# Two-layer compressed interaction network with gathered embeddings and an MLP

A Trainium2 kernel in raw Bass, and a series of changes to it. Each change is traced through the code, then its result is given.

The kernel gathers 32 field embeddings for 512 batch rows and works through 32 groups, each of 128 rows by four embedding dimensions. For each group GpSimd stages rows and tail products, TensorE transposes them into bank 0, ScalarE copies them to SBUF, and the sync engine writes the rows to `turned_x` in DRAM and loads them back as `x_own` and shifted `pairs`. VectorE multiplies these, and TensorE accumulates tails and pairs in bank 1 for the first layer. Its ReLU, split into `c1_hi` and `c1_lo`, is multiplied with `w1` into six rotating banks, whose results ScalarE, VectorE and GpSimd scale by field values and sum, before a final MLP in two parts. Each engine runs its own stream, and cumulative semaphore counts alone order the engines against each other.

## The inputs

The reference program's inputs, by name, type and shape:

~~~text
dense_ctx: float32 [512, 16]
ids: int32 [512, 32]
tbl_0: float32 [1250, 32]
tbl_1: float32 [12500, 32]
tbl_2: float32 [125000, 32]
tbl_3: float32 [12500, 32]
tbl_4: float32 [125000, 32]
tbl_5: float32 [12500, 32]
tbl_6: float32 [12500, 32]
tbl_7: float32 [1000, 32]
tbl_8: float32 [1000, 32]
tbl_9: float32 [12500, 32]
tbl_10: float32 [1000, 32]
tbl_11: float32 [125000, 32]
tbl_12: float32 [125000, 32]
tbl_13: float32 [12500, 32]
tbl_14: float32 [125000, 32]
tbl_15: float32 [125000, 32]
tbl_16: float32 [1000, 32]
tbl_17: float32 [1000, 32]
tbl_18: float32 [12500, 32]
tbl_19: float32 [1000, 32]
tbl_20: float32 [125000, 32]
tbl_21: float32 [1250, 32]
tbl_22: float32 [1000, 32]
tbl_23: float32 [1000, 32]
tbl_24: float32 [1250, 32]
tbl_25: float32 [1250, 32]
tbl_26: float32 [1250, 32]
tbl_27: float32 [1250, 32]
tbl_28: float32 [1000, 32]
tbl_29: float32 [1250, 32]
tbl_30: float32 [1250, 32]
tbl_31: float32 [1000, 32]
W_top1: float32 [272, 512]
b_top1: float32 [512]
W_top2: float32 [512, 256]
b_top2: float32 [256]
W_top3: float32 [256, 1]
L0_rec_filter_0: float32 [1, 1024, 128]
L0_rec_filter_1: float32 [1, 4096, 128]
~~~

## The kernel

This version passes the check below.

~~~python
from contextlib import ExitStack
import numpy as np
import concourse.bass as bass
from concourse import mybir
BATCH, FIELDS, DIM, MAPS = 512, 32, 32, 128
DENSE, HID1, HID2 = 16, 512, 256
P = 128
TILES = BATCH // P
D_GROUP = 4
GROUPS_TILE = DIM // D_GROUP
GROUPS = TILES * GROUPS_TILE
CHUNKS = GROUPS * D_GROUP
SHIFTS = FIELDS // 2
TAIL = FIELDS // 2
KQ = SHIFTS * FIELDS // P
BANK = 512
H_BANK = BANK // MAPS
HQ = FIELDS // H_BANK
TAIL_ROWS = 4 * TAIL
ACT_BANKS = (0, 2, 4, 6)
DVE_BANKS = tuple(hq for hq in range(HQ) if hq not in ACT_BANKS)
ACT_C, DVE_C = len(ACT_BANKS), len(DVE_BANKS)
ACT_N, DVE_N = D_GROUP * ACT_C, D_GROUP * DVE_C
ACT_RING, DVE_RING, PROD_RING = 2, 4, 2 * ACT_C
STT_N = DVE_N * H_BANK
SUM_N = 2 * D_GROUP
assert ACT_C == 4 and ACT_N % ACT_RING == 0 and DVE_N % DVE_RING == 0 and ACT_N % PROD_RING == 0
TURN_AT = (2, 7)
EVACUATE_AT = (3, 0)
PAIRS_AT = {(0, 3): 0, (0, 5): 1, (0, 7): 2, (1, 3): 3}
LOADS = 2 * (P // FIELDS)
L1_AT = {(1, 1): 0, (1, 5): 1, (2, 1): 2, (2, 5): 3, (2, 7): 4}
HIGH_AT, LOW_AT = (3, 0), (3, 1)
BLOCKS = 4
F_BLOCK = FIELDS // BLOCKS
GATHER_CHUNKS = 22
EARLY = slice(0, TILES - 1)
LATE = slice(TILES - 1, TILES)
def mlp_part(tiles):
    return 0 if tiles == EARLY else 1
def cin_tower(nc, dense, ids, tables, w_top1, b_top1, w_top2, b_top2, w_top3, w0_a, w0_b, w1, out):
    f32, f32r, i32 = mybir.dt.float32, mybir.dt.float32r, mybir.dt.int32
    ALU, ACT = mybir.AluOpType, mybir.ActivationFunctionType
    with ExitStack() as ctx:
        def sb(name, shape, dt=f32):
            return ctx.enter_context(nc.sbuf_tensor("sb_" + name, shape, dt))
        def sem(name):
            return ctx.enter_context(nc.semaphore(name))
        ids_sb = sb("ids", [P, TILES, FIELDS], i32)
        ids_next = sb("ids_next", [P, FIELDS], i32)
        rows_next = sb("rows_next", [P, FIELDS, DIM])
        emb = sb("emb", [P, DIM, FIELDS])
        xs = sb("xs", [P, 2, D_GROUP, FIELDS])
        tail_raw = sb("tail_raw", [P, D_GROUP, TAIL])
        tails = sb("tails", [P, 2, D_GROUP * TAIL_ROWS], f32r)
        tails_t = sb("tails_t", [P, 2 * P], f32r)
        x_rows = sb("x_rows", [P, 2, P])
        x_t = sb("x_t", [P, P])
        x_own = sb("x_own", [P, D_GROUP * P])
        pairs = sb("pairs", [P, KQ, D_GROUP * P])
        w0m = sb("w0m", [P, KQ, MAPS])
        w0m_b = sb("w0m_b", [P, KQ, MAPS])
        w0t = sb("w0t", [P, MAPS])
        w0t_b = sb("w0t_b", [P, MAPS])
        w0t_hi = sb("w0t_hi", [P, MAPS], f32r)
        w0t_r = sb("w0t_r", [P, 2, MAPS], f32r)
        ident = sb("ident", [P, P])
        ident_r = sb("ident_r", [P, P], f32r)
        c1_hi = sb("c1_hi", [P, 2, D_GROUP * P], f32r)
        c1_lo = sb("c1_lo", [P, 2, D_GROUP * P], f32r)
        w1_raw = sb("w1_raw", [P, FIELDS, MAPS])
        w1_hi = sb("w1_hi", [P, FIELDS * MAPS], f32r)
        w1_lo = sb("w1_lo", [P, FIELDS * MAPS], f32r)
        prod = sb("prod", [P, PROD_RING, BANK])
        gpair = sb("gpair", [P, 2 * BANK])
        gsum = sb("gsum", [P, D_GROUP, BANK])
        gfold = sb("gfold", [P, D_GROUP, BANK // 2])
        acc = sb("acc", [P, 2, D_GROUP, 2 * MAPS])
        c2 = sb("c2", [P, D_GROUP, MAPS])
        s1 = sb("s1", [P, TILES, D_GROUP * P])
        s2 = sb("s2", [P, TILES, D_GROUP * MAPS])
        wt1 = sb("wt1", [P, 2, HID1])
        wt1_d = sb("wt1_d", [DENSE, HID1])
        wt2 = sb("wt2", [P, HID1 // P, HID2])
        wt3 = sb("wt3", [P, HID2 // P])
        bt1 = sb("bt1", [P, HID1 // P])
        bt2 = sb("bt2", [P, HID2 // P])
        dense_sb = sb("dense", [P, TILES, DENSE])
        dense_t = sb("dense_t", [DENSE, BATCH])
        f1 = sb("f1", [P, BATCH])
        f2b = sb("f2b", [P, TILES, MAPS])
        f2 = sb("f2", [P, BATCH])
        s_half = sb("s_half", [P, 2, TILES, 2 * P])
        h1 = sb("h1", [P, HID1 // P, BATCH])
        h2 = sb("h2", [P, HID2 // P, BATCH])
        y_sb = sb("y", [1, BATCH])
        banks = [ctx.enter_context(nc.psum_tensor(f"bank{i}", [P, BANK], f32)) for i in range(8)]
        ps_turn, ps_c1 = banks[0], banks[1]
        ps_act, ps_dve = banks[2:2 + ACT_RING], banks[2 + ACT_RING:]
        ids_in, w0_in, w1_in, mlp_in = map(sem, ("ids_in", "w0_in", "w1_in", "mlp_in"))
        sums_zeroed = sem("sums_zeroed")
        ids_staged, emb_first, emb_ready, settled = map(sem, ("ids_staged", "emb_first", "emb_ready", "settled"))
        gathered = [sem(f"gathered_{i}") for i in range(BLOCKS)]
        ident_steps, ident_ready, w0_steps, w1_hi_ready, w1_lo_ready = map(sem, ("ident_steps", "ident_ready", "w0_steps", "w1_hi_ready", "w1_lo_ready"))
        xs_ready, row_steps, pairs_ready, tail_used = map(sem, ("xs_ready", "row_steps", "pairs_ready", "tail_used"))
        turned, evacuated, l1_done = map(sem, ("turned", "evacuated", "l1_done"))
        written, spread, sp_settled = map(sem, ("written", "spread", "sp_settled"))
        hi_ready, lo_ready, c1_free = map(sem, ("hi_ready", "lo_ready", "c1_free"))
        act_full, dve_full, products, stt_done = map(sem, ("act_full", "dve_full", "products", "stt_done"))
        sums, folded, final_steps = map(sem, ("sums", "folded", "final_steps"))
        mlp_fold, mlp_turned, mlp_copied = map(sem, ("mlp_fold", "mlp_turned", "mlp_copied"))
        h1_full, h1_ready, h2_full, h2_ready = map(sem, ("h1_full", "h1_ready", "h2_full", "h2_ready"))
        y_full, y_ready, stored = map(sem, ("y_full", "y_ready", "stored"))
        ROW_STEPS = 4
        W0_DMAS, MLP_DMAS = 4, 7
        turned_x = nc.dram_tensor("turned_x", (2, 2 * FIELDS, D_GROUP * P), f32).ap()
        block = ctx.enter_context(nc.Block())
        @block.sync
        def _(sp):
            sp.dma_start(ids_sb[:, :, :], ids.rearrange("(t p) f -> p t f", p=P)).then_inc(ids_in, 16)
            sp.dma_start(w1_raw[:, :, :], w1.rearrange("(h m) n -> m h n", m=MAPS)).then_inc(w1_in, 16)
            sp.dma_start(wt1[:, :, :], w_top1[0:2 * P, :].rearrange("(k p) n -> p k n", p=P)).then_inc(mlp_in, 16)
            sp.dma_start(wt1_d[:, :], w_top1[2 * P:2 * P + DENSE, :]).then_inc(mlp_in, 16)
            sp.dma_start(wt2[:, :, :], w_top2.rearrange("(k p) n -> p k n", p=P)).then_inc(mlp_in, 16)
            sp.dma_start(wt3[:, :], w_top3.rearrange("(k p) o -> p (k o)", p=P),
                         allow_slow_non_contiguous=True).then_inc(mlp_in, 16)
            sp.dma_start(bt1[:, :], b_top1.rearrange("(k p) -> p k", p=P),
                         allow_slow_non_contiguous=True).then_inc(mlp_in, 16)
            sp.dma_start(bt2[:, :], b_top2.rearrange("(k p) -> p k", p=P),
                         allow_slow_non_contiguous=True).then_inc(mlp_in, 16)
            sp.dma_start(dense_sb[:, :, :], dense.rearrange("(t p) f -> p t f", p=P)).then_inc(mlp_in, 16)
            def spread_rows(n, parity):
                slot, row = turned_x[parity], D_GROUP * P
                if not isinstance(n, int) or n >= 2:
                    sp.wait_ge(spread, 16 * LOADS * (n - 1))
                    sp.sem_inc(sp_settled, 1)
                sp.wait_ge(evacuated, 2 * n + 1)
                sp.sem_inc(sp_settled, 1)
                for half in range(2):
                    dst = bass.AP(slot.tensor, slot.offset + half * FIELDS * row, [[P, D_GROUP], [row, FIELDS], [1, P]])
                    sp.dma_start(dst, x_t[:, :]).then_inc(written, 16)
                sp.wait_ge(written, 32 * (n + 1))
                sp.sem_inc(sp_settled, 1)
                if not isinstance(n, int) or n >= 1:
                    sp.wait_ge(pairs_ready, KQ * n)
                    sp.sem_inc(sp_settled, 1)
                for a in range(P // FIELDS):
                    sp.dma_start(x_own[a * FIELDS:(a + 1) * FIELDS, :], slot[0:FIELDS, :]).then_inc(spread, 16)
                if not isinstance(n, int) or n >= 1:
                    sp.wait_ge(l1_done, n)
                    sp.sem_inc(sp_settled, 1)
                for a in range(P // FIELDS):
                    src = bass.AP(slot.tensor, slot.offset + a * row, [[row, FIELDS], [P // FIELDS * row, KQ], [1, row]])
                    sp.dma_start(pairs[a * FIELDS:(a + 1) * FIELDS, :, :], src).then_inc(spread, 16)
            spread_rows(0, 0)
            spread_rows(1, 1)
            with sp.Fori(1, GROUPS // 2) as i:
                spread_rows(2 * i, 0)
                spread_rows(2 * i + 1, 1)
            sp.wait_ge(y_ready, 2)
            sp.dma_start(out.rearrange("b o -> o b"), y_sb[:, :]).then_inc(stored, 16)
            sp.wait_ge(stored, 16)
        @block.gpsimd
        def _(pool):
            def wait(semaphore, value):
                if not isinstance(value, int) or value > 0:
                    pool.wait_ge(semaphore, value)
            def settle():
                pool.sem_inc(settled, 1)
            def gather(src_ids, f):
                nc.gpsimd.indirect_dma_start(
                    out=rows_next[:, f, :], out_offset=None, in_=tables[f],
                    in_offset=bass.IndirectOffsetOnAxis(ap=src_ids, axis=0)).then_inc(gathered[f // F_BLOCK], 16)
            def switch_tile(t):
                for block_sem in gathered:
                    pool.wait_ge(block_sem, 16 * F_BLOCK * (t + 1))
                pool.wait_ge(xs_ready, GROUPS_TILE * t)
                pool.wait_ge(row_steps, ROW_STEPS * GROUPS_TILE * t)
                settle()
                nc.gpsimd.tensor_copy(emb[:, :, :], rows_next[:, :, :].rearrange("p f d -> p d f")).then_inc(emb_ready, 1)
                pool.wait_ge(emb_ready, t)
                settle()
            def stage_rows(n, parity, d0):
                x = emb[:, d0:d0 + D_GROUP, :]
                twice = lambda ap: ap.unsqueeze(2).to_broadcast([P, D_GROUP, 2, TAIL])
                x_a, x_b = twice(x[:, :, 0:TAIL]), twice(x[:, :, TAIL:2 * TAIL])
                slots = tails[:, parity, :].rearrange("p (d a s h) -> p d a s h", d=D_GROUP, a=2, s=2)
                wait(row_steps, ROW_STEPS * n)
                settle()
                nc.gpsimd.tensor_copy(x_rows[:, parity, :].rearrange("p (d f) -> p d f", d=D_GROUP), x).then_inc(row_steps, 1)
                nc.gpsimd.tensor_tensor(out=tail_raw[:, :, :], in0=x[:, :, 0:TAIL], in1=x[:, :, TAIL:2 * TAIL],
                                        op=ALU.mult).then_inc(row_steps, 1)
                nc.gpsimd.tensor_tensor(out=slots[:, :, :, 0, :], in0=x_a, in1=x_b, op=ALU.mult).then_inc(row_steps, 1)
                pool.wait_ge(row_steps, ROW_STEPS * n + 3)
                nc.gpsimd.tensor_tensor(out=slots[:, :, :, 1, :], in0=twice(tail_raw[:, :, :]),
                                        in1=slots[:, :, :, 0, :].bitcast(f32), op=ALU.subtract).then_inc(row_steps, 1)
            def stage_scalars(d0, parity):
                nc.gpsimd.tensor_copy(xs[:, parity, :, :], emb[:, d0:d0 + D_GROUP, 0:FIELDS]).then_inc(xs_ready, 1)
            def add_products(g, c):
                wait(sums, SUM_N * g + 2 * c)
                if c == 0:
                    wait(folded, g)
                pool.wait_ge(products, ACT_N * g + ACT_C * (c + 1))
                both = prod[:, (c % 2) * ACT_C:(c % 2 + 1) * ACT_C, :].rearrange("p k n -> p (k n)")
                nc.gpsimd.tensor_tensor(out=gpair[:, :], in0=both[:, 0:2 * BANK], in1=both[:, 2 * BANK:4 * BANK],
                                        op=ALU.add).then_inc(sums, 1)
                pool.wait_ge(sums, SUM_N * g + 2 * c + 1)
                nc.gpsimd.tensor_tensor(out=gsum[:, c, :], in0=gpair[:, 0:BANK], in1=gpair[:, BANK:2 * BANK],
                                        op=ALU.add).then_inc(sums, 1)
            def fold(g):
                pool.wait_ge(sums, SUM_N * (g + 1))
                wait(final_steps, 3 * g)
                nc.gpsimd.tensor_tensor(out=gfold[:, :, :], in0=gsum[:, :, 0:BANK // 2], in1=gsum[:, :, BANK // 2:BANK],
                                        op=ALU.add).then_inc(folded, 1)
            nc.gpsimd.memset(ident[:, :], 0.0).then_inc(ident_steps, 1)
            pool.wait_ge(ident_steps, 1)
            nc.gpsimd.affine_select(out=ident[:, :], in_=ident[:, :], compare_op=ALU.not_equal, fill=1.0, base=0,
                                    pattern=[[-1, P]], channel_multiplier=1).then_inc(ident_steps, 1)
            pool.wait_ge(ids_in, 16)
            for f in range(FIELDS):
                gather(ids_sb[:, 0, f:f + 1], f)
            pool.wait_ge(emb_first, BLOCKS)
            stage_rows(0, 0, 0)
            stage_scalars(0, 0)
            stage_rows(1, 1, D_GROUP)
            def batch_tile(t, last):
                for j in range(GROUPS_TILE):
                    g = GROUPS_TILE * t + j
                    for c in range(D_GROUP):
                        q = D_GROUP * j + c
                        if not last:
                            if q == 0:
                                nc.gpsimd.tensor_copy(ids_next[:, :], ids_sb[:, t + 1, :]).then_inc(ids_staged, 1)
                                pool.wait_ge(ids_staged, t + 1)
                                settle()
                            if q < GATHER_CHUNKS:
                                for f in range(q * FIELDS // GATHER_CHUNKS, (q + 1) * FIELDS // GATHER_CHUNKS):
                                    gather(ids_next[:, f:f + 1], f)
                        if c == 1 and not (last and j == GROUPS_TILE - 1):
                            wait(products, ACT_N * g)
                            wait(stt_done, STT_N * g)
                            settle()
                            stage_scalars(D_GROUP * ((j + 1) % GROUPS_TILE), (j + 1) % 2)
                        if c == 1 and not (last and j >= GROUPS_TILE - 2):
                            if j == GROUPS_TILE - 2:
                                switch_tile(t + 1)
                            pool.wait_ge(turned, g + 1)
                            stage_rows(g + 2, j % 2, D_GROUP * ((j + 2) % GROUPS_TILE))
                        add_products(g, c)
                    fold(g)
            batch_tile(0, False)
            with pool.Fori(1, TILES - 1) as t:
                batch_tile(t, False)
            batch_tile(TILES - 1, True)
        @block.tensor
        def _(pe):
            def turn(n, parity):
                pe.wait_ge(row_steps, ROW_STEPS * (n + 1))
                if not isinstance(n, int) or n >= 1:
                    pe.wait_ge(evacuated, 2 * n)
                nc.tensor.transpose(ps_turn[:, 0:P], x_rows[:, parity, :], ident[:, :])
                for j in range(2):
                    last = nc.tensor.transpose(ps_turn[:, (j + 1) * P:(j + 2) * P].bitcast(f32r),
                                               tails[:, parity, j * P:(j + 1) * P], ident_r[:, :])
                last.then_inc(turned, 1)
            def layer1(n, step):
                if step == 0:
                    pe.wait_ge(evacuated, 2 * n + 2)
                    if not isinstance(n, int) or n >= 1:
                        pe.wait_ge(c1_free, n)
                    by_parity = ps_c1[:, :].rearrange("p (j s b) -> p s j b", s=2, b=P)
                    for s in range(2):
                        last = nc.tensor.matmul(by_parity[:, s], w0t_r[:, s, :], tails_t[:, :], start=s == 0, stop=False)
                    last.then_inc(tail_used, 1)
                else:
                    kq = step - 1
                    pe.wait_ge(pairs_ready, KQ * n + step)
                    last = nc.tensor.matmul(ps_c1[:, :], w0m[:, kq, :], pairs[:, kq, :], start=False, stop=step == KQ)
                    if step == KQ:
                        last.then_inc(l1_done, 1)
            def group(g, parity, first=False, before_last=False, last=False):
                pe.wait_ge(hi_ready, g + 1)
                pe.wait_ge(lo_ready, g + 1)
                for c in range(D_GROUP):
                    hi, lo = (x[:, parity, c * P:(c + 1) * P] for x in (c1_hi, c1_lo))
                    for hq in range(HQ):
                        if last and (c, hq) == (3, 0):
                            turn_features(EARLY)
                        if (c, hq) == TURN_AT and not (last or before_last):
                            turn(g + 2, parity)
                        if not last:
                            if (c, hq) in L1_AT:
                                layer1(g + 1, L1_AT[c, hq])
                        if hq in ACT_BANKS:
                            k = ACT_C * c + ACT_BANKS.index(hq)
                            if not (first and k < ACT_RING):
                                pe.wait_ge(products, ACT_N * g + k + 1 - ACT_RING)
                            bank, full = ps_act[k % ACT_RING], act_full
                        else:
                            k = DVE_C * c + DVE_BANKS.index(hq)
                            if not (first and k < DVE_RING):
                                pe.wait_ge(stt_done, STT_N * g + H_BANK * (k + 1 - DVE_RING))
                            bank, full = ps_dve[k % DVE_RING], dve_full
                        cols = slice(hq * BANK, (hq + 1) * BANK)
                        nc.tensor.matmul(bank[:, :], hi, w1_hi[:, cols], start=True, stop=False)
                        nc.tensor.matmul(bank[:, :], hi, w1_lo[:, cols], start=False, stop=False)
                        nc.tensor.matmul(bank[:, :], lo, w1_hi[:, cols], start=False, stop=True).then_inc(full, 1)
            def turn_features(tiles):
                part = mlp_part(tiles)
                if part == 0:
                    pe.wait_ge(mlp_in, 16 * MLP_DMAS)
                else:
                    pe.wait_ge(h2_ready, HID2 // P)
                for i, t in enumerate(range(tiles.start, tiles.stop)):
                    last = nc.tensor.transpose(ps_turn[0:DENSE, i * P:(i + 1) * P], dense_sb[:, t, :], ident[:, :])
                last.then_inc(mlp_turned, 1)
                pe.wait_ge(mlp_fold, 4 * (part + 1))
                for i, t in enumerate(range(tiles.start, tiles.stop)):
                    last = nc.tensor.transpose(ps_c1[:, i * P:(i + 1) * P], f2b[:, t, :], ident[:, :])
                last.then_inc(mlp_turned, 1)
            def mlp(tiles):
                part, cols = mlp_part(tiles), slice(tiles.start * P, tiles.stop * P)
                n = cols.stop - cols.start
                pe.wait_ge(mlp_copied, 2 * (part + 1))
                for m in range(HID1 // P):
                    if m == 2:
                        pe.wait_ge(products, ACT_N * GROUPS)
                    if m == 2 and part:
                        pe.wait_ge(y_ready, part)
                    maps, bank = slice(m * P, (m + 1) * P), banks[m]
                    nc.tensor.matmul(bank[:, 0:n], wt1[:, 0, maps], f1[:, cols], start=True, stop=False)
                    nc.tensor.matmul(bank[:, 0:n], wt1[:, 1, maps], f2[:, cols], start=False, stop=False)
                    nc.tensor.matmul(bank[:, 0:n], wt1_d[:, maps], dense_t[:, cols], start=False, stop=True).then_inc(h1_full, 1)
                for m in range(HID2 // P):
                    for k in range(HID1 // P):
                        if m == 0:
                            pe.wait_ge(h1_ready, HID1 // P * part + max(k, 1) + 1)
                        last = nc.tensor.matmul(banks[m][:, 0:n], wt2[:, k, m * P:(m + 1) * P], h1[:, k, cols],
                                                start=k == 0, stop=k == HID1 // P - 1)
                    last.then_inc(h2_full, 1)
                for k in range(HID2 // P):
                    pe.wait_ge(h2_ready, HID2 // P * part + k + 1)
                    last = nc.tensor.matmul(banks[2][0:1, 0:n], wt3[:, k:k + 1], h2[:, k, cols], start=k == 0, stop=k == HID2 // P - 1)
                last.then_inc(y_full, 1)
            pe.wait_ge(ident_steps, 2)
            pe.wait_ge(ident_ready, 1)
            turn(0, 0)
            turn(1, 1)
            pe.wait_ge(w0_steps, 7)
            for step in range(KQ + 1):
                layer1(0, step)
            pe.wait_ge(w1_hi_ready, 1)
            pe.wait_ge(w1_lo_ready, 1)
            group(0, 0, first=True)
            with pe.Fori(0, (GROUPS - 2) // 2 - 1) as i:
                group(2 * i + 1, 1)
                group(2 * i + 2, 0)
            group(GROUPS - 3, 1)
            group(GROUPS - 2, 0, before_last=True)
            group(GROUPS - 1, 1, last=True)
            mlp(EARLY)
            turn_features(LATE)
            mlp(LATE)
        @block.scalar
        def _(act):
            for src, dst in (w0_a, w0m), (w0_b, w0m_b):
                act.dma_start(dst[:, :, :], src[0:KQ * P, :].rearrange("(k p) n -> p k n", p=P)).then_inc(w0_in, 16)
            for src, dst in (w0_a, w0t), (w0_b, w0t_b):
                repeated = bass.AP(src.tensor, src.offset + KQ * P * MAPS, [[0, P // TAIL], [MAPS, TAIL], [1, MAPS]])
                act.dma_start(dst[:, :], repeated).then_inc(w0_in, 16)
            act.wait_ge(w1_in, 16)
            nc.scalar.activation(w1_hi[:, :], w1_raw[:, :, :].rearrange("p h n -> p (h n)"), ACT.Copy).then_inc(w1_hi_ready, 1)
            def evacuate(n):
                later = not isinstance(n, int) or n >= 1
                act.wait_ge(turned, n + 1)
                if later:
                    act.wait_ge(written, 32 * n)
                nc.scalar.activation(x_t[:, :], ps_turn[:, 0:P], ACT.Copy).then_inc(evacuated, 1)
                if later:
                    act.wait_ge(tail_used, n)
                nc.scalar.activation(tails_t[:, :], ps_turn[:, P:3 * P], ACT.Copy).then_inc(evacuated, 1)
            def high_part(n, parity):
                act.wait_ge(l1_done, n + 1)
                nc.scalar.activation(c1_hi[:, parity, :], ps_c1[:, :], ACT.Relu).then_inc(hi_ready, 1)
            def group(g, parity, first=False, before_last=False, last=False):
                act.wait_ge(xs_ready, g + 1)
                for c in range(D_GROUP):
                    for hq in range(HQ):
                        if (c, hq) == EVACUATE_AT and not (last or before_last):
                            evacuate(g + 2)
                        if not last:
                            if (c, hq) == HIGH_AT:
                                high_part(g + 1, 1 - parity)
                        if hq not in ACT_BANKS:
                            continue
                        i = ACT_BANKS.index(hq)
                        k = ACT_C * c + i
                        if i == 0 and (c >= 2 or not first):
                            act.wait_ge(sums, SUM_N * g + 2 * (c - 2) + 1)
                        act.wait_ge(act_full, ACT_N * g + k + 1)
                        for j in range(H_BANK):
                            h = hq * H_BANK + j
                            cols = slice(j * MAPS, (j + 1) * MAPS)
                            last_product = nc.scalar.activation(prod[:, k % PROD_RING, cols], ps_act[k % ACT_RING][:, cols],
                                                                ACT.Copy, scale=xs[:, parity, c, h:h + 1])
                        last_product.then_inc(products, 1)
            def copy_features(tiles):
                part, cols = mlp_part(tiles), slice(tiles.start * P, tiles.stop * P)
                n = cols.stop - cols.start
                act.wait_ge(mlp_turned, 2 * part + 1)
                nc.scalar.activation(dense_t[:, cols], ps_turn[0:DENSE, 0:n], ACT.Copy).then_inc(mlp_copied, 1)
                act.wait_ge(mlp_turned, 2 * part + 2)
                nc.scalar.activation(f2[:, cols], ps_c1[:, 0:n], ACT.Copy).then_inc(mlp_copied, 1)
            evacuate(0)
            high_part(0, 0)
            evacuate(1)
            group(0, 0, first=True)
            with act.Fori(0, (GROUPS - 2) // 2 - 1) as i:
                group(2 * i + 1, 1)
                group(2 * i + 2, 0)
            group(GROUPS - 3, 1)
            group(GROUPS - 2, 0, before_last=True)
            group(GROUPS - 1, 1, last=True)
            copy_features(EARLY)
            for tiles in (EARLY, LATE):
                part, cols = mlp_part(tiles), slice(tiles.start * P, tiles.stop * P)
                n = cols.stop - cols.start
                if part:
                    copy_features(tiles)
                for m in range(HID1 // P):
                    act.wait_ge(h1_full, HID1 // P * part + m + 1)
                    nc.scalar.activation(h1[:, m, cols], banks[m][:, 0:n], ACT.Relu, bias=bt1[:, m:m + 1]).then_inc(h1_ready, 1)
                for m in range(HID2 // P):
                    act.wait_ge(h2_full, HID2 // P * part + m + 1)
                    nc.scalar.activation(h2[:, m, cols], banks[m][:, 0:n], ACT.Relu, bias=bt2[:, m:m + 1]).then_inc(h2_ready, 1)
                act.wait_ge(y_full, part + 1)
                nc.scalar.activation(y_sb[:, cols], banks[2][0:1, 0:n], ACT.Copy).then_inc(y_ready, 1)
        @block.vector
        def _(dve):
            nc.vector.memset(s1[:, :, :], 0.0).then_inc(sums_zeroed, 1)
            nc.vector.memset(s2[:, :, :], 0.0).then_inc(sums_zeroed, 1)
            dve.wait_ge(ident_steps, 2)
            nc.vector.tensor_copy(ident_r[:, :], ident[:, :]).then_inc(ident_ready, 1)
            dve.wait_ge(w0_in, 16 * W0_DMAS)
            nc.vector.memset(w0m_b[0:FIELDS, 0, :], 0.0).then_inc(w0_steps, 1)
            nc.vector.tensor_tensor(out=w0t[:, :], in0=w0t[:, :], in1=w0t_b[:, :], op=ALU.add).then_inc(w0_steps, 1)
            dve.wait_ge(w0_steps, 2)
            nc.vector.tensor_tensor(out=w0m[:, :, :], in0=w0m[:, :, :], in1=w0m_b[:, :, :], op=ALU.add)
            nc.vector.tensor_copy(w0t_hi[:, :], w0t[:, :])
            dve.wait_ge(sums_zeroed, 1)
            nc.vector.tensor_copy(w0t_r[:, :, :].rearrange("p s m -> p (s m)"), s1[:, 0, 0:2 * MAPS]).then_inc(w0_steps, 1)
            dve.wait_ge(w0_steps, 3)
            for s in range(2):
                rows = slice(s * TAIL_ROWS, (s + 1) * TAIL_ROWS)
                nc.vector.tensor_copy(w0t_r[rows, s, :], w0t[rows, :]).then_inc(w0_steps, 1)
            dve.wait_ge(w0_steps, 5)
            for s in range(2):
                rows = slice(s * TAIL_ROWS + TAIL_ROWS // 2, (s + 1) * TAIL_ROWS)
                nc.vector.tensor_tensor(out=w0t_r[rows, s, :], in0=w0t[rows, :], in1=w0t_hi[rows, :].bitcast(f32),
                                        op=ALU.subtract).then_inc(w0_steps, 1)
            dve.wait_ge(w1_hi_ready, 1)
            nc.vector.tensor_tensor(out=w1_lo[:, :], in0=w1_raw[:, :, :].rearrange("p h n -> p (h n)"),
                                    in1=w1_hi[:, :].bitcast(f32), op=ALU.subtract).then_inc(w1_lo_ready, 1)
            for i in range(BLOCKS):
                fields = slice(i * F_BLOCK, (i + 1) * F_BLOCK)
                dve.wait_ge(gathered[i], 16 * F_BLOCK)
                nc.vector.tensor_copy(emb[:, :, fields], rows_next[:, fields, :].rearrange("p f d -> p d f")).then_inc(emb_first, 1)
            def make_pairs(n, kq):
                if kq == 0:
                    dve.wait_ge(spread, 16 * LOADS * (n + 1))
                nc.vector.tensor_tensor(out=pairs[:, kq, :], in0=pairs[:, kq, :], in1=x_own[:, :],
                                        op=ALU.mult).then_inc(pairs_ready, 1)
            def low_part(n, parity, tile):
                dve.wait_ge(hi_ready, n + 1)
                nc.vector.scalar_tensor_tensor(out=c1_lo[:, parity, :], in0=ps_c1[:, :], scalar=0.0,
                                               in1=c1_hi[:, parity, :].bitcast(f32), op0=ALU.max,
                                               op1=ALU.subtract).then_inc(lo_ready, 1)
                dve.wait_ge(c1_free, n)
                nc.vector.scalar_tensor_tensor(out=s1[:, tile, :], in0=ps_c1[:, :], scalar=0.0, in1=s1[:, tile, :],
                                               op0=ALU.max, op1=ALU.add).then_inc(c1_free, 1)
            def finish(n, parity, tile, step):
                if step == 0:
                    dve.wait_ge(folded, n + 1)
                    nc.vector.tensor_tensor(out=acc[:, parity, :, :], in0=acc[:, parity, :, :], in1=gfold[:, :, :],
                                            op=ALU.add).then_inc(final_steps, 1)
                elif step == 1:
                    dve.wait_ge(final_steps, 3 * n + 1)
                    nc.vector.tensor_tensor(out=c2[:, :, :], in0=acc[:, parity, :, 0:MAPS],
                                            in1=acc[:, parity, :, MAPS:2 * MAPS], op=ALU.add).then_inc(final_steps, 1)
                else:
                    dve.wait_ge(final_steps, 3 * n + 2)
                    nc.vector.scalar_tensor_tensor(out=s2[:, tile, :], in0=c2[:, :, :].rearrange("p d n -> p (d n)"),
                                                   scalar=0.0, in1=s2[:, tile, :], op0=ALU.max,
                                                   op1=ALU.add).then_inc(final_steps, 1)
            def group(g, parity, tile_next, tile_before, first=False, last=False):
                dve.wait_ge(xs_ready, g + 1)
                for c in range(D_GROUP):
                    if c == D_GROUP - 1 and not first:
                        dve.wait_ge(final_steps, 3 * g)
                    i = 0
                    for hq in range(HQ):
                        if (c, hq) in PAIRS_AT and not last:
                            make_pairs(g + 1, PAIRS_AT[c, hq])
                        if (c, hq) == LOW_AT and not last:
                            low_part(g + 1, 1 - parity, tile_next)
                        if last and (c, hq) == (2, 0):
                            fold_features(EARLY)
                        if hq in ACT_BANKS:
                            continue
                        k = DVE_C * c + DVE_BANKS.index(hq)
                        if c == 1 and not first and k > DVE_C:
                            finish(g - 1, 1 - parity, tile_before, k - DVE_C - 1)
                        dve.wait_ge(dve_full, DVE_N * g + k + 1)
                        bank = ps_dve[k % DVE_RING]
                        for j in range(H_BANK):
                            h = hq * H_BANK + j
                            half = acc[:, parity, c, (i % 2) * MAPS:(i % 2 + 1) * MAPS]
                            source = bank[:, j * MAPS:(j + 1) * MAPS]
                            x_h = xs[:, parity, c, h:h + 1]
                            if i < 2:
                                ins = nc.vector.tensor_scalar(half, source, x_h, None, ALU.mult)
                            else:
                                dve.wait_ge(stt_done, STT_N * g + H_BANK * k + j - 1)
                                ins = nc.vector.scalar_tensor_tensor(out=half, in0=source, scalar=x_h, in1=half,
                                                                     op0=ALU.mult, op1=ALU.add)
                            ins.then_inc(stt_done, 1)
                            i += 1
            def fold_features(tiles):
                part = mlp_part(tiles)
                f1_t = f1[:, :].rearrange("p (t b) -> p t b", t=TILES)
                for m, (src, dst) in enumerate(((s2, f2b[:, tiles, :]), (s1, f1_t[:, tiles, :]))):
                    nc.vector.tensor_tensor(out=s_half[:, m, tiles, :], in0=src[:, tiles, 0:2 * P],
                                            in1=src[:, tiles, 2 * P:4 * P], op=ALU.add).then_inc(mlp_fold, 1)
                    dve.wait_ge(mlp_fold, 4 * part + 2 * m + 1)
                    nc.vector.tensor_tensor(out=dst, in0=s_half[:, m, tiles, 0:P], in1=s_half[:, m, tiles, P:2 * P],
                                            op=ALU.add).then_inc(mlp_fold, 1)
            dve.wait_ge(sums_zeroed, 2)
            for kq in range(KQ):
                make_pairs(0, kq)
            low_part(0, 0, 0)
            group(0, 0, 0, 0, first=True)
            with dve.Fori(0, (GROUPS - 2) // 2) as i:
                group(2 * i + 1, 1, (i + 1) // 4, i // 4)
                group(2 * i + 2, 0, (2 * i + 3) // 8, (2 * i + 1) // 8)
            group(GROUPS - 1, 1, None, TILES - 1, last=True)
            dve.wait_ge(stt_done, STT_N * GROUPS)
            for step in range(3):
                finish(GROUPS - 1, 1, TILES - 1, step)
            dve.wait_ge(final_steps, 3 * GROUPS)
            fold_features(LATE)
def kernel(**inputs):
    import concourse.bacc as bacc
    from concourse.bass_utils import run_bass_kernel_spmd
    nc = bacc.Bacc("TRN2", target_bir_lowering=False, num_devices=1)
    h, k = np.arange(FIELDS)[None, :], np.arange(SHIFTS + 1)[:, None]
    other = (h + k) % FIELDS
    rows_a = (h * FIELDS + other).reshape(-1)[:SHIFTS * FIELDS + TAIL]
    rows_b = (other * FIELDS + h).reshape(-1)[:SHIFTS * FIELDS + TAIL]
    filter_0 = np.asarray(inputs["L0_rec_filter_0"])[0]
    arrays = {"dense_ctx": inputs["dense_ctx"], "ids": inputs["ids"]}
    arrays |= {f"tbl_{f}": inputs[f"tbl_{f}"] for f in range(FIELDS)}
    arrays |= {name: inputs[name] for name in ("W_top1", "b_top1", "W_top2", "b_top2", "W_top3")}
    arrays |= {"w0_a": filter_0[rows_a], "w0_b": filter_0[rows_b],
               "w1": np.asarray(inputs["L0_rec_filter_1"])[0]}
    arrays = {name: np.ascontiguousarray(a) for name, a in arrays.items()}
    ap = {name: nc.dram_tensor(name, a.shape, mybir.dt.from_np(a.dtype), kind="ExternalInput").ap()
          for name, a in arrays.items()}
    y = nc.dram_tensor("y", (BATCH, 1), mybir.dt.float32, kind="ExternalOutput").ap()
    cin_tower(nc, ap["dense_ctx"], ap["ids"], [ap[f"tbl_{f}"] for f in range(FIELDS)], ap["W_top1"], ap["b_top1"],
              ap["W_top2"], ap["b_top2"], ap["W_top3"], ap["w0_a"], ap["w0_b"], ap["w1"], y)
    r = run_bass_kernel_spmd(nc, [arrays], core_ids=[0])
    return r.results[0]["y"]
~~~

## The check

Each version is built for the chip and then run in the instruction-level simulator with its race detector on. The run must end, and the outputs must be finite and agree with the reference within bounds. A version can fail by a data race (a PSUM bank conflict among them), a semaphore race, a deadlock, NaN or inf, wrong values, a read of memory that it has not written, or a refusal by the build. The simulator fills memory that was never written with NaN and refuses most reads of bytes that still belong to an earlier tile.

## Change 1, to the kernel above

~~~diff
--- before.py
+++ after.py
@@ -255,10 +255,11 @@
         @block.tensor
         def _(pe):
             def turn(n, parity):
-                pe.wait_ge(row_steps, ROW_STEPS * (n + 1))
+                pe.wait_ge(row_steps, ROW_STEPS * n + 1)
                 if not isinstance(n, int) or n >= 1:
                     pe.wait_ge(evacuated, 2 * n)
-                nc.tensor.transpose(ps_turn[:, 0:P], x_rows[:, parity, :], ident[:, :])
+                nc.tensor.transpose(ps_turn[:, 0:P], x_rows[:, parity, :], ident[:, :]).then_inc(turned, 1)
+                pe.wait_ge(row_steps, ROW_STEPS * (n + 1))
                 for j in range(2):
                     last = nc.tensor.transpose(ps_turn[:, (j + 1) * P:(j + 2) * P].bitcast(f32r),
                                                tails[:, parity, j * P:(j + 1) * P], ident_r[:, :])
~~~

The change adds a `turned` increment to the first transpose in `turn`, gates that transpose on `ROW_STEPS * n + 1`, and moves the full `row_steps` wait ahead of the two tail transposes. Two things are to be checked: whether `x_rows` is completely written once `row_steps` reaches `ROW_STEPS * n + 1`, and whether the thresholds on `turned` in `evacuate` and `batch_tile` imply that all the transposes they depend on are finished.

`stage_rows` waits for `row_steps` at `ROW_STEPS * n`, then issues four counted Pool instructions: the copy into `x_rows`, two products, and, behind one more wait, the subtraction into `tails`. Each Pool core takes its instructions in order, so no later one completes on all cores before the copy. The count `ROW_STEPS * n + 1` covers `x_rows`.

`turned` now rises by two per turn. In `batch_tile` the threshold `g + 1` no longer covers `turn(g)`, but `add_products(g, 0)` has already waited for products of group g, whose matmuls follow `turn(g)` on TensorE. `evacuate` has no such cover. In `evacuate(0)` the value 1 comes from the first transpose, which fills columns 0:128 of `ps_turn`. After the `x_t` copy, the `tails_t` copy reads columns 128:384 with no further wait, since `later` is false. Nothing makes ScalarE wait while TensorE is held at `row_steps` 4, behind three more Pool instructions, so it can read those columns of bank 0 before anything has written them.

The tail transposes are also unordered against the `x_t` read of bank 0, but that race shows only if they issue before the bad read stops the run.

Verdict: it reads memory that it has not written, or goes out of bounds.

Result: the version read memory that it had not written, or went out of bounds.

~~~text
RuntimeError: Attempt to read data for psum tensor bank0 (id: 1) accessed memory that's uninitialized
~~~

## Change 2, to the kernel above

This one passes the check and is taken as given; later changes start from it.

~~~diff
--- before.py
+++ after.py
@@ -28,7 +28,6 @@
 TURN_AT = (2, 7)
 EVACUATE_AT = (3, 0)
 PAIRS_AT = {(0, 3): 0, (0, 5): 1, (0, 7): 2, (1, 3): 3}
-LOADS = 2 * (P // FIELDS)
 L1_AT = {(1, 1): 0, (1, 5): 1, (2, 1): 2, (2, 5): 3, (2, 7): 4}
 HIGH_AT, LOW_AT = (3, 0), (3, 1)
 BLOCKS = 4
@@ -104,7 +103,8 @@
         ident_steps, ident_ready, w0_steps, w1_hi_ready, w1_lo_ready = map(sem, ("ident_steps", "ident_ready", "w0_steps", "w1_hi_ready", "w1_lo_ready"))
         xs_ready, row_steps, pairs_ready, tail_used = map(sem, ("xs_ready", "row_steps", "pairs_ready", "tail_used"))
         turned, evacuated, l1_done = map(sem, ("turned", "evacuated", "l1_done"))
-        written, spread, sp_settled = map(sem, ("written", "spread", "sp_settled"))
+        written, own_spread, sp_settled = map(sem, ("written", "own_spread", "sp_settled"))
+        spread = [sem(f"spread_{kq}") for kq in range(KQ)]
         hi_ready, lo_ready, c1_free = map(sem, ("hi_ready", "lo_ready", "c1_free"))
         act_full, dve_full, products, stt_done = map(sem, ("act_full", "dve_full", "products", "stt_done"))
         sums, folded, final_steps = map(sem, ("sums", "folded", "final_steps"))
@@ -132,8 +132,9 @@
             def spread_rows(n, parity):
                 slot, row = turned_x[parity], D_GROUP * P
                 if not isinstance(n, int) or n >= 2:
-                    sp.wait_ge(spread, 16 * LOADS * (n - 1))
-                    sp.sem_inc(sp_settled, 1)
+                    for loaded in (own_spread, *spread):
+                        sp.wait_ge(loaded, 16 * (n - 1))
+                        sp.sem_inc(sp_settled, 1)
                 sp.wait_ge(evacuated, 2 * n + 1)
                 sp.sem_inc(sp_settled, 1)
                 for half in range(2):
@@ -144,14 +145,14 @@
                 if not isinstance(n, int) or n >= 1:
                     sp.wait_ge(pairs_ready, KQ * n)
                     sp.sem_inc(sp_settled, 1)
-                for a in range(P // FIELDS):
-                    sp.dma_start(x_own[a * FIELDS:(a + 1) * FIELDS, :], slot[0:FIELDS, :]).then_inc(spread, 16)
+                own = bass.AP(slot.tensor, slot.offset, [[0, P // FIELDS], [row, FIELDS], [1, row]])
+                sp.dma_start(x_own[:, :], own).then_inc(own_spread, 16)
                 if not isinstance(n, int) or n >= 1:
                     sp.wait_ge(l1_done, n)
                     sp.sem_inc(sp_settled, 1)
-                for a in range(P // FIELDS):
-                    src = bass.AP(slot.tensor, slot.offset + a * row, [[row, FIELDS], [P // FIELDS * row, KQ], [1, row]])
-                    sp.dma_start(pairs[a * FIELDS:(a + 1) * FIELDS, :, :], src).then_inc(spread, 16)
+                for kq in range(KQ):
+                    src = bass.AP(slot.tensor, slot.offset + kq * P // FIELDS * row, [[row, P // FIELDS], [row, FIELDS], [1, row]])
+                    sp.dma_start(pairs[:, kq, :], src).then_inc(spread[kq], 16)
             spread_rows(0, 0)
             spread_rows(1, 1)
             with sp.Fori(1, GROUPS // 2) as i:
@@ -244,7 +245,7 @@
                         if c == 1 and not (last and j >= GROUPS_TILE - 2):
                             if j == GROUPS_TILE - 2:
                                 switch_tile(t + 1)
-                            pool.wait_ge(turned, g + 1)
+                            pool.wait_ge(turned, 2 * g + 2)
                             stage_rows(g + 2, j % 2, D_GROUP * ((j + 2) % GROUPS_TILE))
                         add_products(g, c)
                     fold(g)
@@ -255,10 +256,11 @@
         @block.tensor
         def _(pe):
             def turn(n, parity):
-                pe.wait_ge(row_steps, ROW_STEPS * (n + 1))
+                pe.wait_ge(row_steps, ROW_STEPS * n + 1)
                 if not isinstance(n, int) or n >= 1:
                     pe.wait_ge(evacuated, 2 * n)
-                nc.tensor.transpose(ps_turn[:, 0:P], x_rows[:, parity, :], ident[:, :])
+                nc.tensor.transpose(ps_turn[:, 0:P], x_rows[:, parity, :], ident[:, :]).then_inc(turned, 1)
+                pe.wait_ge(row_steps, ROW_STEPS * (n + 1))
                 for j in range(2):
                     last = nc.tensor.transpose(ps_turn[:, (j + 1) * P:(j + 2) * P].bitcast(f32r),
                                                tails[:, parity, j * P:(j + 1) * P], ident_r[:, :])
@@ -370,12 +372,13 @@
                 act.dma_start(dst[:, :], repeated).then_inc(w0_in, 16)
             act.wait_ge(w1_in, 16)
             nc.scalar.activation(w1_hi[:, :], w1_raw[:, :, :].rearrange("p h n -> p (h n)"), ACT.Copy).then_inc(w1_hi_ready, 1)
-            def evacuate(n):
+            def evacuate(n, bank=ps_turn):
                 later = not isinstance(n, int) or n >= 1
-                act.wait_ge(turned, n + 1)
+                act.wait_ge(turned, 2 * n + (2 if bank is ps_turn else 1))
                 if later:
                     act.wait_ge(written, 32 * n)
                 nc.scalar.activation(x_t[:, :], ps_turn[:, 0:P], ACT.Copy).then_inc(evacuated, 1)
+                act.wait_ge(turned, 2 * n + 2)
                 if later:
                     act.wait_ge(tail_used, n)
                 nc.scalar.activation(tails_t[:, :], ps_turn[:, P:3 * P], ACT.Copy).then_inc(evacuated, 1)
@@ -467,7 +470,8 @@
                 nc.vector.tensor_copy(emb[:, :, fields], rows_next[:, fields, :].rearrange("p f d -> p d f")).then_inc(emb_first, 1)
             def make_pairs(n, kq):
                 if kq == 0:
-                    dve.wait_ge(spread, 16 * LOADS * (n + 1))
+                    dve.wait_ge(own_spread, 16 * (n + 1))
+                dve.wait_ge(spread[kq], 16 * (n + 1))
                 nc.vector.tensor_tensor(out=pairs[:, kq, :], in0=pairs[:, kq, :], in1=x_own[:, :],
                                         op=ALU.mult).then_inc(pairs_ready, 1)
             def low_part(n, parity, tile):
~~~

## Change 3, on top of change 2

~~~diff
--- before.py
+++ after.py
@@ -372,9 +372,9 @@
                 act.dma_start(dst[:, :], repeated).then_inc(w0_in, 16)
             act.wait_ge(w1_in, 16)
             nc.scalar.activation(w1_hi[:, :], w1_raw[:, :, :].rearrange("p h n -> p (h n)"), ACT.Copy).then_inc(w1_hi_ready, 1)
-            def evacuate(n, bank=ps_turn):
+            def evacuate(n):
                 later = not isinstance(n, int) or n >= 1
-                act.wait_ge(turned, 2 * n + (2 if bank is ps_turn else 1))
+                act.wait_ge(turned, 2 * n + 1)
                 if later:
                     act.wait_ge(written, 32 * n)
                 nc.scalar.activation(x_t[:, :], ps_turn[:, 0:P], ACT.Copy).then_inc(evacuated, 1)
~~~

The change drops the `bank` parameter of `evacuate` and lets its copy into `x_t` start at `turned` equal to `2 * n + 1`, for every call. Two things are to be checked: whether the copy into `tails_t` still follows both tail transposes, and whether no TensorE write to the bank of `ps_turn` can overlap the ScalarE read that fills `x_t`.

`turn(n)` takes `turned` to 2n + 1 with the transpose of `x_rows` and to 2n + 2 with the second tail transpose. `evacuate` keeps `act.wait_ge(turned, 2 * n + 2)` ahead of the `tails_t` copy, and matmuls complete in program order, so both tail transposes are done by then. That place holds.

All three transposes write `banks[0]` on 128 partitions: columns 0:128, 128:256 and 256:384, together 1536 bytes of one 2 KiB bank. After the first, TensorE waits only for `row_steps` at `ROW_STEPS * (n + 1)`, a count that Pool raises. Its wait for `evacuated` at 2n stands before the first transpose and speaks of the previous turn. At n = 0 the ScalarE read is released by `turned` at 1 and the TensorE write by `row_steps` at 4, and neither waits for the other.

Disjoint columns do not help. The Trainium skill, "PSUM — Partial Sum Buffer", states that two engines in the same bank and quadrant collide whatever bytes they touch, and that the hardware does not arbitrate. The first turn already races on bank 0.

Verdict: it fails with a data race.

Result: the version failed with a data race.

~~~text
PsumBankConflict: PSUM bank conflict (core 0): PE WRITE(bank0) and the earlier Activation READ(bank0) both use PSUM bank 0, partitions 0-31, and nothing orders them: the earlier instruction is Activation instruction #6 and engine PE is only synchronized with Activation instructions through #5. Two engines may not access one 2048-byte PSUM bank within the same 32-partition quadrant at the same time, reads included and whether or not their bytes overlap (here partitions 0-127 on Activation and 0-127 on PE): the bank is one single-ported RAM per partition and the hardware does not arbitrate. On trn2 the NEFF runs to completion and NRT reports TRAINIUM_NC_ERROR_TYPE_PSUM_COLLISION (NRT_EXEC_COMPLETED_WITH_ERR, code 1004), a colliding read can return corrupted data and a colliding Activation or DVE write is mostly dropped; measured for every pairing of a PE write, an Activation read or write and a DVE read or write in one block, clean across quadrants and across banks. Order the two with a semaphore wait, or put them on different banks. (neuron-cc's scheduler fences such pairs, in a pass concourse does not run; Tile serializes the accesses to each PSUM bank.)
[cut]
~~~

## Change 4, on top of change 2

~~~diff
--- before.py
+++ after.py
@@ -255,14 +255,14 @@
             batch_tile(TILES - 1, True)
         @block.tensor
         def _(pe):
-            def turn(n, parity):
+            def turn(n, parity, bank=ps_turn):
                 pe.wait_ge(row_steps, ROW_STEPS * n + 1)
                 if not isinstance(n, int) or n >= 1:
                     pe.wait_ge(evacuated, 2 * n)
                 nc.tensor.transpose(ps_turn[:, 0:P], x_rows[:, parity, :], ident[:, :]).then_inc(turned, 1)
                 pe.wait_ge(row_steps, ROW_STEPS * (n + 1))
                 for j in range(2):
-                    last = nc.tensor.transpose(ps_turn[:, (j + 1) * P:(j + 2) * P].bitcast(f32r),
+                    last = nc.tensor.transpose(bank[:, (j + 1) * P:(j + 2) * P].bitcast(f32r),
                                                tails[:, parity, j * P:(j + 1) * P], ident_r[:, :])
                 last.then_inc(turned, 1)
             def layer1(n, step):
@@ -346,7 +346,7 @@
                 last.then_inc(y_full, 1)
             pe.wait_ge(ident_steps, 2)
             pe.wait_ge(ident_ready, 1)
-            turn(0, 0)
+            turn(0, 0, ps_act[0])
             turn(1, 1)
             pe.wait_ge(w0_steps, 7)
             for step in range(KQ + 1):
@@ -378,10 +378,11 @@
                 if later:
                     act.wait_ge(written, 32 * n)
                 nc.scalar.activation(x_t[:, :], ps_turn[:, 0:P], ACT.Copy).then_inc(evacuated, 1)
-                act.wait_ge(turned, 2 * n + 2)
+                if bank is not ps_turn:
+                    act.wait_ge(turned, 2 * n + 2)
                 if later:
                     act.wait_ge(tail_used, n)
-                nc.scalar.activation(tails_t[:, :], ps_turn[:, P:3 * P], ACT.Copy).then_inc(evacuated, 1)
+                nc.scalar.activation(tails_t[:, :], bank[:, P:3 * P], ACT.Copy).then_inc(evacuated, 1)
             def high_part(n, parity):
                 act.wait_ge(l1_done, n + 1)
                 nc.scalar.activation(c1_hi[:, parity, :], ps_c1[:, :], ACT.Relu).then_inc(hi_ready, 1)
@@ -414,7 +415,7 @@
                 nc.scalar.activation(dense_t[:, cols], ps_turn[0:DENSE, 0:n], ACT.Copy).then_inc(mlp_copied, 1)
                 act.wait_ge(mlp_turned, 2 * part + 2)
                 nc.scalar.activation(f2[:, cols], ps_c1[:, 0:n], ACT.Copy).then_inc(mlp_copied, 1)
-            evacuate(0)
+            evacuate(0, ps_act[0])
             high_part(0, 0)
             evacuate(1)
             group(0, 0, first=True)
~~~

The change sends the first turn's tail transposes to `ps_act[0]`, has `evacuate(0)` read them there, and makes the second `turned` wait in `evacuate` conditional on the bank. Two things are to be checked: whether `evacuate` waits for every transpose it reads and shares no bank with a running one, and whether `group(0, 0, first=True)` writes `ps_act[0]` only after `tails_t` has been copied from it.

`evacuate(0, ps_act[0])` waits for `turned` at 1, raised by the transpose into columns 0:128 of bank 0, and copies them into `x_t`. The tail transposes of `turn(0, 0, ps_act[0])` write `banks[2]`, so the read and the writes that may run beside it use different banks. TensorE next writes bank 0 in `turn(1, 1)`, behind `evacuated` at 2. Since `bank is not ps_turn`, ScalarE then waits for `turned` at 2, which the second tail transpose raises; matmuls complete in program order, so both are done before `bank[:, P:3 * P]` is read. Every other call keeps the default bank and waits for 2n + 2 before its first copy, which covers its second copy as well.

`group(0, 0, first=True)` skips the `products` wait at k = 0 and writes `ps_act[0]`. Before it on TensorE's stream stand `turn(1, 1)` and `layer1(0, 0)`, each waiting for `evacuated` at 2. `evacuate(0)` gives exactly two increments, the second when the `tails_t` copy completes. Bank 2 is therefore overwritten only after that copy.

Verdict: it passes the check.

Result: the version passed the check.
